# Two layers of equivariant graph message passing with node normalisation

A Trainium2 kernel in raw Bass, and a series of changes to it. Each change is traced through the code, then its result is given.

`load_and_embed` multiplies the node columns by the embedding weights on the tensor engine; the scalar engine writes `keep["rows"]` and stores `src_table`, and the vector engine writes `keep["sc"]`. `sum_over_edges` serves both layers: gpsimd gathers the source rows of 224 chunks of 7 tiles into a ring of 4 slots, the vector engine builds spread matrices from `keep["y"]`, the tensor engine sums each window of 32 nodes, and sync reads and rewrites the totals through `slab`. Between the layers `close_layer_0` combines node rows with a sine and a cosine of `keep["angle"]`, normalises them in 7 groups of 7 tiles and stores `x1_table`. Semaphores order the engines inside a block. Each function opens its own `nc.Block()`, and what an engine has waited for before its block ends holds for every engine in the next block: `sp.wait_ge(x1_stored, 16 * NG)` is what orders sync's store of `x1_table` before gpsimd's gathers from it.

## The inputs

The reference program's inputs, by name, type and shape:

~~~text
x: float32 [6250, 160]
src: int32 [200000]
dst: int32 [200000]
edge_attr_4: float32 [200000, 4]
edge_attr_8: float32 [200000, 8]
node_vec1: float32 [6250, 1]
L0_gnn_W_sc_s: float32 [64, 64]
L0_gnn_W_sc_v: float32 [32, 32]
L0_gnn_W1_s: float32 [64, 64]
L0_gnn_W1_v: float32 [32, 32]
L0_gnn_W2_s: float32 [96, 64]
L0_gnn_W2_v: float32 [96, 32]
L0_gnn_W3: float32 [96, 1]
L0_gnn_fcW1: float32 [8, 64]
L0_gnn_fcW2: float32 [64, 192]
L1_gnn_W1: float32 [64, 64]
L1_gnn_W2: float32 [32, 64]
L1_gnn_W3: float32 [64, 32]
L1_gnn_W4: float32 [32, 32]
L1_gnn_W5: float32 [32, 32]
L1_gnn_Ws: float32 [64, 64]
L1_gnn_Wv: float32 [32, 32]
~~~

## The kernel

This version passes the check below. Parts that the changes do not touch are left out, as marked.

~~~python
from contextlib import ExitStack
import numpy as np
import concourse.bass as bass
from concourse import mybir
ALU = mybir.AluOpType
ACT = mybir.ActivationFunctionType
F32 = mybir.dt.float32
I32 = mybir.dt.int32
BF16 = mybir.dt.bfloat16
AX = mybir.AxisListType
P = 128
NODES, EDGES = 6250, 200000
MUL0, MUL1 = 64, 32
D = MUL0 + 3 * MUL1
NY = 4
RAD, HID = 8, 64
WNUM = 2 * MUL0 + 2 * MUL1
CH = 7
CHUNK = CH * P
NCH = -(-EDGES // CHUNK)
RING = 4
assert NCH % RING == 0
TILES = NCH * CH
EPAD = TILES * P
WIN = P // NY
FRONT = (CH + 1) // 2
SPAN = FRONT * P
G = 7
NT = -(-NODES // P)
NG = NT // G
PAIRS = [(a, b) for b in range(3) for a in range(3)]
TERMS = len(PAIRS) - 1
K_HALF = TERMS * RAD
assert 2 * K_HALF <= P
STEP_EDGES = RING * CHUNK
SUB = RAD * STEP_EDGES // P
XT_RING = 3
assert NG * G == NT and NG % XT_RING == 1
LOOPS = NCH // RING
ROW = NY * D
BLOCKS = ROW // P
PIECE = 512
TOTAL_ROWS = (LOOPS - 1) * PIECE
BATCH = 5
EARLY, LATE = 2, (LOOPS - 1) // BATCH - 2
EARLY_NODES = EARLY * BATCH * PIECE // NY
assert TOTAL_ROWS >= (NODES + WIN) * NY
PROD = 2 * D
OUTS = (1 + D, D)
INV3, INV6 = 1 / np.sqrt(3.0), 1 / np.sqrt(6.0)
MIX = 1 / np.sqrt(MUL0 + MUL1)
C1 = np.sqrt(3.0 / (MUL0 + 2 * MUL1))
LIN_S, LIN_V = 1 / np.sqrt(MUL0), 1 / np.sqrt(MUL1)
NEIGHBORS = 10.0
EPS = 1e-5
TURN = 2 * np.pi
TURN_HI = 6.28125
TURN_MID = float(np.float32(TURN - TURN_HI))
TURN_LO = float(TURN - TURN_HI - TURN_MID)
ROUND = 1.5 * 2.0**23
PI_IN = 3.1415925
def split_in_three(nc, dve, value, rest, parts):
    nc.vector.tensor_copy(parts[:, 0, :], value)
    dve.drain()
    nc.vector.tensor_tensor(rest, value, parts[:, 0, :], ALU.subtract)
    dve.drain()
    nc.vector.tensor_copy(parts[:, 1, :], rest)
    dve.drain()
    nc.vector.tensor_tensor(rest, rest, parts[:, 1, :], ALU.subtract)
    dve.drain()
    return nc.vector.tensor_copy(parts[:, 2, :], rest)
def store_parts(eng, keep, i, b, parts, stored):
    eng.dma_start(keep["radial_parts"].rearrange("(l a p j) -> l p a j", a=3, p=P, j=SUB)[
        bass.ds(i * 3 + b, 1)].rearrange("l p a j -> (l p) a j"), parts).then_inc(stored, 16)
def load_and_embed(nc, io, keep):
    with ExitStack() as ctx:
        def sb(name, shape, dt=F32):
            return ctx.enter_context(nc.sbuf_tensor(name, shape, dt))
        def sem(name):
            return ctx.enter_context(nc.semaphore(name))
# ... lines 81 to 84 left out
        map0_scale = sb("map0_scale", [P, BLOCKS, 1])
        dst_int = sb("dst_int", [P, TILES], I32)
        dst_chunks = sb("dst_chunks", [NCH // 2, 2, CHUNK], I32)
        warm = sb("warm", [P, 1])
        raw = sb("first_raw", [P, 2 * SUB])
        rest = sb("first_rest", [P, 2 * SUB])
        parts = sb("first_parts", [P, 3, 2 * SUB], BF16)
        fc1_rows = sb("fc1_rows", [P, 2 * HID])
# ... lines 93 to 97 left out
        banks = ctx.enter_context(nc.psum_tensor("embed_banks", [P, G, 512], F32))
        embed_in = sem("embed_in")
        embed_scaled = sem("embed_scaled")
        weights_in = sem("weights_in")
        attr_in = sem("attr_in")
        xt_in = [sem(f"xt_in_slot{h}_") for h in range(XT_RING)]
        embedded = sem("embedded")
        rows_out = sem("rows_out")
        self_out = sem("self_out")
        rows_stored = sem("rows_stored")
        zeros_made = sem("zeros_made")
        chunks_in = sem("chunks_in")
        ranges_made = sem("ranges_made")
        ranges_stored = sem("ranges_stored")
        ranges_in = sem("ranges_in")
        dst_in = sem("dst_in")
        src_in = sem("src_in")
        raw_in = sem("first_raw_in")
        split = sem("first_split")
        parts_stored = sem("first_parts_stored")
        block = ctx.enter_context(nc.Block())
        weights = (("map0", keep["map0"]), ("map0_scale", map0_scale), ("fc1_rows", fc1_rows), ("fc1_masks", fc1_masks), ("fc2", keep["fc2"]),
                   ("window_nodes", keep["window_nodes"]), ("identity", keep["identity"]),
                   ("harmonic_mask", keep["harmonic_mask"]))
        @block.sync
        def _(sp):
            def load_columns(g):
                h, cols = g % XT_RING, slice(g * (G * P), (g + 1) * (G * P))
                sp.dma_start(xt_a[:, h, :], io["x_t"][0:P, cols]).then_inc(xt_in[h], 16)
                sp.dma_start(xt_b[:, h, :], io["x_t"][P:D, cols]).then_inc(xt_in[h], 16)
            def clear(k):
                rows = keep["total0"][k * (BATCH * PIECE):(k + 1) * (BATCH * PIECE), :]
                sp.dma_start(rows.rearrange("(k p r) f -> p k (r f)", p=P, r=PIECE // P),
                             keep["zeros"][:].unsqueeze(1).broadcast_to([P, BATCH, PIECE // P * D])
                             ).then_inc(keep["early_zeros"], 16)
            sp.dma_start(embed_a[:], io["embed_a"]).then_inc(embed_in, 16)
            sp.dma_start(embed_b[:], io["embed_b"]).then_inc(embed_in, 16)
            load_columns(0)
            sp.dma_start(keep["attr"][:], io["attr"]).then_inc(attr_in, 16)
            load_columns(1)
            load_columns(2)
            for name, place in weights:
                sp.dma_start(place[:], io[name]).then_inc(weights_in, 16)
            for i in range(2):
                sp.dma_start(raw[:, i * SUB:(i + 1) * SUB], io["radial"][i]).then_inc(raw_in, 16)
            for g in range(XT_RING, NG):
                sp.wait_ge(embedded, (g - XT_RING + 1) * G)
                load_columns(g)
            sp.wait_ge(split, 1)
            for i in range(2):
                for b in range(3):
                    store_parts(sp, keep, i, b, parts[:, :, i * SUB:(i + 1) * SUB], parts_stored)
            sp.wait_ge(zeros_made, 1)
            clear(0)
            sp.wait_ge(rows_stored, 16 * NG)
            for k in range(1, EARLY):
                clear(k)
            sp.wait_ge(parts_stored, 32 * 3)
        @block.tensor
        def _(pe):
            pe.wait_ge(embed_scaled, 2)
            def embed_group(g, i, h):
                pe.wait_ge(xt_in[h], i * 32 + 32)
                for t in range(G):
                    pe.wait_ge(self_out, g * G + (t + 1))
                    out = banks[:, t, 0:2 * D].rearrange("p (a f) -> p a f", a=2)
                    cols = slice(t * P, t * P + P)
                    pe.matmul(out[:, :, 0:P], xt_a[:, h, cols], embed_a[:], start=True, stop=True)
                    pe.matmul(out[:, :, P:], xt_b[:, h, cols], embed_b[:], start=True, stop=True).then_inc(embedded, 1)
            with pe.Fori(0, NG // XT_RING) as i:
                for h in range(XT_RING):
                    embed_group(i * XT_RING + h, i, h)
            embed_group(NG - 1, NG // XT_RING, 0)
        @block.scalar
        def _(act):
            act.wait_ge(zeros_made, 1)
            nc.scalar.activation(warm[:], keep["zeros"][:, 0:1], ACT.Copy)
            act.wait_ge(attr_in, 16)
            with act.Fori(0, NG) as g:
                for t in range(G):
                    n = g * G + t
                    act.wait_ge(embedded, n + 1)
                    nc.scalar.activation(keep["rows"][:, bass.ds(n, 1), :].rearrange("p t f -> p (t f)"),
                                         banks[:, t, 0:D], ACT.Copy, scale=keep["attr"][:, bass.ds(n, 1)]
                                         ).then_inc(rows_out, 1)
                act.wait_ge(rows_out, g * G + G)
                act.dma_start(keep["src_table"].rearrange("(t p) f -> p t f", p=P)[:, bass.ds(g * G, G), :],
                              keep["rows"][:, bass.ds(g * G, G), :]).then_inc(rows_stored, 16)
            act.wait_ge(rows_stored, 16 * NG)
        @block.vector
        def _(dve):
# ... lines 189 to 191 left out
            dve.wait_ge(embed_in, 32)
            nc.vector.tensor_scalar(embed_a[0:MUL0], embed_a[0:MUL0], float(LIN_S), None, ALU.mult)
            nc.vector.tensor_scalar(embed_a[MUL0:], embed_a[MUL0:], float(LIN_V), None,
                                    ALU.mult).then_inc(embed_scaled, 1)
            nc.vector.tensor_scalar(embed_b[:], embed_b[:], float(LIN_V), None, ALU.mult).then_inc(embed_scaled, 1)
            dve.wait_ge(chunks_in, 16)
            nc.vector.tensor_reduce(range_rows[:, :, 0], dst_chunks[:], AX.X, ALU.min)
            nc.vector.tensor_reduce(range_rows[:, :, 1], dst_chunks[:], AX.X, ALU.max).then_inc(ranges_made, 1)
            dve.wait_ge(attr_in, 16)
            def take_self(groups):
                with dve.Fori(*groups) as g:
                    for t in range(G):
                        n = g * G + t
                        dve.wait_ge(rows_out, n + 1)
                        nc.vector.tensor_scalar(keep["sc"][:, bass.ds(n, 1), :].rearrange("p t f -> p (t f)"),
                                                banks[:, t, D:2 * D], keep["attr"][:, bass.ds(n, 1)], None,
                                                ALU.mult).then_inc(self_out, 1)
            take_self((0, 2))
            dve.wait_ge(raw_in, 32)
            split_in_three(nc, dve, raw[:], rest[:], parts).then_inc(split, 1)
            take_self((2, 3))
            dve.wait_ge(ranges_in, 16)
# ... lines 214 to 223 left out
            for first, then in ((1 / P, -(P - 1) / (2 * P)), (1.0, ROUND), (1.0, -ROUND)):
                dve.drain()
                nc.vector.tensor_scalar(least[:, at, 0:LOOPS], least[:, at, 0:LOOPS], first, then, ALU.mult, ALU.add)
            dve.drain()
            nc.vector.tensor_copy(keep["ready"][:], least[:, at, 0:LOOPS])
# ... lines 229 to 232 left out
            dve.wait_ge(weights_in, 16 * len(weights))
            nc.vector.tensor_scalar(keep["fc2"][:], keep["fc2"][:], float(1 / np.sqrt(HID)), None, ALU.mult)
            split_in_three(nc, dve, fc1_rows[:], fc1_rest[:], fc1_parts)
            dve.drain()
            nc.vector.tensor_scalar(fc1_rows[:], fc1_parts[:, 0, :], fc1_masks[:, 0:1], None, ALU.mult)
            dve.drain()
            nc.vector.scalar_tensor_tensor(fc1_rows[:], fc1_parts[:, 1, :], fc1_masks[:, 1:2], fc1_rows[:],
                                           ALU.mult, ALU.add)
            dve.drain()
            nc.vector.scalar_tensor_tensor(keep["fc1"][:], fc1_parts[:, 2, :], fc1_masks[:, 2:3], fc1_rows[:],
                                           ALU.mult, ALU.add)
            nc.vector.tensor_tensor(keep["map0"][:], keep["map0"][:],
                                    map0_scale[:].broadcast_to([P, BLOCKS, OUTS[0]]), ALU.mult)
            dve.drain()
            nc.vector.tensor_scalar(keep["map0"][:, :, 0:1], keep["map0"][:, :, 0:1], 0.1, None, ALU.mult)
            take_self((5, NG))
        @block.gpsimd
        def _(pool):
            pool.dma_start(dst_chunks[:], io["dst_chunks"]).then_inc(chunks_in, 16)
            pool.dma_start(keep["src"][:], io["src"]).then_inc(src_in, 16)
            pool.dma_start(dst_int[:], io["dst"]).then_inc(dst_in, 16)
            pool.wait_ge(ranges_made, 1)
            pool.dma_start(keep["range_table"].rearrange("a (p q) -> (a p) q", q=4),
                           range_rows[:].rearrange("p a b -> p (a b)")).then_inc(ranges_stored, 16)
            pool.wait_ge(ranges_stored, 16)
            pool.dma_start(keep["ranges"][:], keep["range_table"].broadcast_to([P, 2 * NCH])).then_inc(ranges_in, 16)
            for part in range(2):
                if part == 0:
                    pool.wait_ge(embedded, 3 * G)
                else:
                    pool.wait_ge(rows_stored, 16 * NG)
                half = slice(part * (TILES // 2), (part + 1) * (TILES // 2))
                pool.dma_start(keep["y"][:, half, :], io["y"][:, half, :]).then_inc(keep["y_in"], 16)
            pool.wait_ge(src_in, 16)
            pool.wait_ge(dst_in, 16)
            pool.wait_ge(ranges_in, 16)
def sum_over_edges(nc, io, keep, layer, result=None):
    weighted = layer == 0
    table = keep["src_table"] if weighted else keep["x1_table"]
    total = keep["total0"] if weighted else keep["total1"]
    width = PROD if weighted else D
    with ExitStack() as ctx:
        def sb(name, shape, dt=F32):
            return ctx.enter_context(nc.sbuf_tensor(f"{name}{layer}", shape, dt))
        def sem(name):
            return ctx.enter_context(nc.semaphore(f"{name}{layer}"))
        def psum(name, shape):
            return ctx.enter_context(nc.psum_tensor(f"{name}{layer}", shape, F32))
# ... lines 281 to 295 left out
        if weighted:
            product = sb("product", [P, 2, CH, PROD])
            radial = sb("radial", [2 * K_HALF, 2, SPAN], BF16)
            raw = sb("raw", [P, SUB])
            rest = sb("rest", [P, SUB])
            parts = sb("parts", [P, 3, SUB], BF16)
            hidden = sb("hidden", [2 * HID, SPAN])
# ... lines 303 to 343 left out
        NB = len(banks_of)
        def node_counter(eng, name):
            counter = eng.alloc_register(f"{name}{layer}")
            eng.reg_mov(counter, 0)
            return counter
        def tile_of(eng, counter):
            return eng.snap(counter, min_val=0, max_val=NT - 1)
        def if_ready(eng, i, counter, work):
            ready = eng.value_load(keep["ready"][0:1, bass.ds(i, 1)])
            tile = tile_of(eng, counter)
            with eng.If(ready > tile):
                work(tile)
                eng.reg_add(counter, counter, 1)
        def if_begun(eng, begun, counter, work):
            first, tile = eng.snap(begun), tile_of(eng, counter)
            with eng.If(first > tile):
                work(tile)
                eng.reg_add(counter, counter, 1)
        def over_rest(eng, counter, *works):
            with eng.Fori(tile_of(eng, counter), NT) as tile:
                for work in works:
                    work(tile)
        def over_chunks(eng, step):
            with eng.Fori(0, NCH // RING - 1) as i:
                for h in range(RING):
                    step(i * RING + h, i, h)
            for h in range(RING):
                step(NCH - RING + h, NCH // RING - 1, h)
        def is_last(c, ahead):
            return isinstance(c, int) and c + ahead >= NCH
        def lap(i, h, ring):
            return i * (RING // ring) + (h // ring + 1)
        def bounds(eng, c, addressed=False):
            known = dict(min_val=0, max_val=NODES - 1) if addressed else {}
            lo = eng.value_load(keep["ranges"][0:1, bass.ds(c * 2, 1)], **known)
            hi = eng.value_load(keep["ranges"][0:1, bass.ds(c * 2 + 1, 1)], **known)
            return lo, hi
        def stage_indices(copy, c, h):
            copy(indices[:, h, :], keep["src"][:, bass.ds(c * CH, CH)]).then_inc(indices_ready, 1)
        @block.gpsimd
        def _(pool):
            def gather(c, h):
                pool.wait_ge(indices_ready, c + 1)
                pool.sem_inc(gathers_begun, 1)
                for k in range(CH):
                    pool.indirect_dma_start(
                        gathered[:, h, k, :], None, table,
                        bass.IndirectOffsetOnAxis(indices[:, h, k:k + 1], axis=0),
                    ).then_inc(rows_in[h], 16)
            for c in range(RING):
                gather(c, c)
            def gather_ahead(c, i, h):
                if is_last(c, RING):
                    return
                if weighted:
                    pool.wait_ge(w_used, (c + 1) * NB)
                else:
                    pool.wait_ge(chunk_summed, c + 1)
                gather(c + RING, h)
            over_chunks(pool, gather_ahead)
        @block.sync
        def _(sp):
            passes = sp.alloc_register(f"sp_passes{layer}")
            sp.reg_mov(passes, 0)
            if weighted:
                sp.wait_ge(keep["early_zeros"], 16 * EARLY)
            sp.dma_start(slab[:], total[0:P, :]).then_inc(slab_stored, 16)
            begun = node_counter(sp, "sp_begun")
            def load_node(tile):
                n = sp.snap(passes)
                sp.wait_ge(slab_stored, n * 16 + 16)
                sp.sem_inc(totals_complete, 1)
                sp.wait_ge(transposed, tile + 1)
                sp.dma_start(sums[:], total[0:NT * P * NY, :].rearrange("(t p d) f -> t p (d f)", p=P, d=NY)[
                    bass.ds(tile, 1)].rearrange("t p f -> p (t f)")).then_inc(sums_in, 16)
            def add_windows(c, early=False):
                lo, hi = bounds(sp, c, addressed=True)
                if early:
                    with sp.If(hi >= EARLY_NODES - WIN):
                        sp.wait_ge(zeros_in_loop, 16 * BATCH * LATE)
                        sp.sem_inc(late_rows_seen, 1)
                with sp.Fori(lo, hi + 1, WIN) as base:
                    n = sp.snap(passes)
                    rows = total[bass.ds(base * NY, P), :]
                    sp.wait_ge(slab_stored, n * 16 + 16)
                    sp.dma_start(slab[:], rows).then_inc(slab_in, 16)
                    sp.wait_ge(window_added, n + 2)
                    sp.dma_start(rows, slab[:]).then_inc(slab_stored, 16)
                    sp.reg_add(passes, passes, 1)
            def loop_step(i, early=False):
                if_ready(sp, i, begun, load_node)
                for h in range(RING):
                    add_windows(i * RING + h, early)
            if weighted:
                with sp.Fori(0, LATE) as i:
                    loop_step(i, early=True)
                sp.wait_ge(zeros_in_loop, 16 * BATCH * LATE)
            with sp.Fori(LATE if weighted else 0, LOOPS) as i:
                loop_step(i)
            over_rest(sp, begun, load_node)
            n = sp.snap(passes)
            sp.wait_ge(slab_stored, n * 16 + 16)
            sp.sem_inc(all_stored, 1)
        @block.tensor
        def _(pe):
            def make_hidden(c, i, h):
                pe.wait_ge(radial_in[h % 2], lap(i, h, 2) * 16)
                if not (isinstance(c, int) and c == 0):
                    pe.wait_ge(hid_active, c)
                pe.matmul(hid_bank[:, 0:SPAN], keep["fc1"][:], radial[:, h % 2, :],
                          start=True, stop=True).then_inc(hid_ready, 1)
# ... lines 455 to 472 left out
            def sum_window(h, n, made, count):
                pe.wait_ge(window_added, n + 1)
                pe.wait_ge(made, count + 1)
                for k in range(CH):
                    mm = pe.matmul(window[:, 0:width], spread[:, h % 2, k, :],
                                   product[:, h % 2, k, :] if weighted else gathered[:, h, k, :],
                                   start=(k == 0), stop=(k == CH - 1))
                mm.then_inc(window_ready, 1)
                pe.reg_add(passes, passes, 1)
            def sum_windows(c, i, h):
                if not weighted:
                    pe.wait_ge(rows_in[h], lap(i, h, RING) * (16 * CH))
                sum_window(h, pe.snap(passes), spread_ready, c)
                lo, hi = bounds(pe, c)
                with pe.If(hi - lo >= WIN):
                    with pe.Fori(lo + WIN, hi + 1, WIN):
                        sum_window(h, pe.snap(passes), more_spread, pe.snap(extra))
                        pe.reg_add(extra, extra, 1)
            def turn_node(tile):
                pe.wait_ge(sums_in, tile * 16 + 16)
                pe.wait_ge(results_out, tile + 1)
                for k in range(BLOCKS):
                    out = turn_bank[:, k * P:(k + 1) * P] if k < BLOCKS - 1 else map_bank[:, 0:P]
                    mm = pe.transpose(out, sums[:, k * P:(k + 1) * P], keep["identity"][:])
                mm.then_inc(transposed, 1)
            def map_node(tile):
                pe.wait_ge(turned_out, tile + 1)
                for k in range(BLOCKS):
                    mm = pe.matmul(results, turned[:, k * P:(k + 1) * P], node_map[:, k, :],
                                   start=(k == 0), stop=(k == BLOCKS - 1))
                mm.then_inc(mapped, 1)
# ... lines 504 to 522 left out
        def _(act):
            def turn_out(tile):
                act.wait_ge(transposed, tile + 2)
                nc.scalar.copy(turned[:, 0:512], turn_bank[:])
                nc.scalar.copy(turned[:, 512:], map_bank[:, 0:P]).then_inc(turned_out, 1)
            def take_results(tile):
                act.wait_ge(mapped, tile + 1)
                if weighted:
                    nc.scalar.copy(keep["rows"][:, bass.ds(tile, 1), :].rearrange("p t f -> p (t f)"), results[:, 1:])
                    nc.scalar.copy(keep["angle"][:, bass.ds(tile, 1)], results[:, 0:1]).then_inc(results_out, 1)
                else:
                    act.wait_ge(relus_used, tile + 1)
                    nc.scalar.activation(relus[:], results, ACT.Relu).then_inc(results_out, 1)
            begun, done = node_counter(act, "act_begun"), node_counter(act, "act_done")
            act.sem_inc(results_out, 1)
            if not weighted:
                closed = node_counter(act, "act_closed")
                def close_node(tile):
                    act.wait_ge(var_ready, tile + 1)
                    nc.scalar.activation(norm[:, 1:2], norm[:, 0:1], ACT.Sqrt).then_inc(std_ready, 1)
                    act.wait_ge(normed, tile + 1)
                    act.dma_start(result.rearrange("(t p) f -> p t f", p=P)[:, bass.ds(tile, 1), :],
                                  keep["rows"][:, bass.ds(tile, 1), :]).then_inc(result_stored, 16)
                for c in range(RING):
                    stage_indices(nc.scalar.copy, c, c)
# ... lines 548 to 561 left out
            def load_radial(i, h):
                i, h = i + h // RING, h % RING
                if h == 0 and not isinstance(i, int):
                    act.wait_ge(parts_stored, i * 48)
                at = i * (len(PAIRS) * RAD * STEP_EDGES) + h * CHUNK
                rows = keep["radial_parts"][bass.ds(at, K_HALF * STEP_EDGES)].rearrange("(k e) -> k e", e=STEP_EDGES)
                act.dma_start(radial[:, h % 2, :],
                              rows[:, 0:2 * SPAN].rearrange("k (b e) -> b k e", b=2)).then_inc(radial_in[h % 2], 16)
            load_radial(0, 0)
            load_radial(0, 1)
            def activate(c, i, h):
                if not (isinstance(c, int) and c == 0):
                    act.wait_ge(w_ready, c * NB)
                act.wait_ge(hid_ready, c + 1)
                nc.scalar.activation(hidden[:], hid_bank[:, 0:SPAN], ACT.Silu,
                                     scale=float(1 / np.sqrt(RAD))).then_inc(hid_active, 1)
                if not is_last(c, 2):
                    load_radial(i, h + 2)
            def clear(table, at):
                return act.dma_start(table[bass.ds(at, PIECE), :].rearrange("(p r) f -> p (r f)", p=P),
                                     keep["zeros"][:])
            def loop_step(i, late=False, group=None):
                if group is not None:
                    act.dma_start(keep["x"][:, bass.ds(group * G, G), :],
                                  io["x"][:, bass.ds(group * G, G), :]).then_inc(x_in, 16)
                act.dma_start(raw[:], io["radial"].rearrange("l p j -> p l j")[:, bass.ds(i + 2, 1), :].rearrange(
                    "p l j -> p (l j)")).then_inc(raw_in, 16)
# ... lines 589 to 616 left out
            act.wait_ge(next_zeros, 16 * (LOOPS - 1))
            act.wait_ge(x_in, 16 * NG)
        @block.vector
        def _(dve):
            passes = dve.alloc_register(f"dve_passes{layer}")
            dve.reg_mov(passes, 0)
            def weigh(c, i, h):
# ... lines 624 to 627 left out
                for b, tiles in enumerate(banks_of):
# ... lines 629 to 635 left out
                    for j, k in enumerate(tiles):
                        last = nc.vector.tensor_tensor(
# ... lines 638 to 641 left out
                            gathered[:, slot, k, MUL0:D].rearrange("p (c u) -> p c u", c=3).unsqueeze(1).broadcast_to(
                                [P, 2, 3, MUL1]), ALU.mult)
                    last.then_inc(w_used, 1)
            def make_spread(c, h, first, made):
# ... lines 646 to 649 left out
                nc.vector.tensor_tensor(
                    spread[:, h % 2, :, :].rearrange("p k (n d) -> p k n d", d=NY),
                    chosen[:, h % 2, :, :].unsqueeze(3).broadcast_to([P, CH, WIN, NY]),
                    keep["y"][:, bass.ds(c * CH, CH), :].unsqueeze(2).broadcast_to([P, CH, WIN, NY]),
                    ALU.mult).then_inc(made, 1)
            def first_spread(c, h):
                make_spread(c, h, keep["first_node"][:, bass.ds(c, 1)], spread_ready)
            def add_window(n):
                dve.wait_ge(slab_in, n * 16 + 16)
                dve.wait_ge(window_ready, n + 1)
                if not weighted:
                    nc.vector.tensor_tensor(slab[:], window[:, 0:D], slab[:], ALU.add).then_inc(window_added, 1)
                else:
                    nc.vector.scalar_tensor_tensor(slab[:], window[:, 0:D], keep["harmonic_mask"][:, 0:1],
                                                   slab[:], ALU.mult, ALU.add)
                    dve.drain()
                    nc.vector.scalar_tensor_tensor(slab[:], window[:, D:PROD], keep["harmonic_mask"][:, 1:2],
                                                   slab[:], ALU.mult, ALU.add).then_inc(window_added, 1)
                dve.reg_add(passes, passes, 1)
            def sum_windows(c, h):
                lo, hi = bounds(dve, c)
                add_window(dve.snap(passes))
                with dve.If(hi - lo >= WIN):
                    nc.vector.tensor_copy(base[:], keep["first_node"][:, bass.ds(c, 1)])
                    with dve.Fori(lo + WIN, hi + 1, WIN):
                        n = dve.snap(passes)
                        dve.drain()
                        nc.vector.tensor_scalar(base[:], base[:], float(WIN), None, ALU.add)
                        dve.drain()
                        make_spread(c, h, base[:], more_spread)
                        add_window(n)
                dve.sem_inc(chunk_summed, 1)
            if weighted:
                dve.wait_ge(keep["y_in"], 32)
            dve.sem_inc(window_added, 1)
            if weighted:
                dve.sem_inc(parts_stored, 48)
                for c in range(RING):
                    stage_indices(nc.vector.tensor_copy, c, c)
                weigh(0, 0, 0)
            first_spread(0, 0)
            def normalise_node(tile):
                row = keep["rows"][:, bass.ds(tile, 1), :].rearrange("p t f -> p (t f)")
                dve.wait_ge(results_out, tile + 2)
                nc.vector.scalar_tensor_tensor(row, row, 2.0, relus[:], ALU.mult, ALU.add).then_inc(relus_used, 1)
                dve.drain()
                nc.vector.bn_stats(stats6[:], row)
                dve.drain()
                nc.vector.bn_aggr(moments[:], stats6[:])
                dve.drain()
                nc.vector.tensor_scalar(norm[:, 0:1], moments[:, 1:2], EPS, None, ALU.add).then_inc(var_ready, 1)
                dve.wait_ge(std_ready, tile + 1)
                nc.vector.reciprocal(norm[:, 2:3], norm[:, 1:2])
                dve.drain()
                nc.vector.scalar_tensor_tensor(norm[:, 3:4], moments[:, 0:1], -1.0, norm[:, 2:3], ALU.mult, ALU.mult)
                dve.drain()
                nc.vector.tensor_scalar(row, row, norm[:, 2:3], norm[:, 3:4], ALU.mult, ALU.add).then_inc(normed, 1)
            def step(c, i, h):
                if not is_last(c, 1):
# ... lines 709 to 712 left out
                if weighted and h == 0 and not is_last(c, RING):
                    dve.wait_ge(raw_in, i * 16 + 16)
                    dve.wait_ge(parts_stored, i * 48 + 48)
                    split_in_three(nc, dve, raw[:], rest[:], parts).then_inc(split, 1)
                if not weighted and h == 3:
                    if_ready(dve, i, begun, normalise_node)
# ... lines 719 to 724 left out
def close_layer_0(nc, io, keep):
    with ExitStack() as ctx:
        def sb(name, shape, dt=F32):
            return ctx.enter_context(nc.sbuf_tensor(name, shape, dt))
        def sem(name):
            return ctx.enter_context(nc.semaphore(name))
# ... lines 731 to 734 left out
        angles = sb("angles", [P, 2, NT])
        sines = sb("sines", [P, 2, NT])
        sine_attr = sb("sine_attr", [P, NT])
        stats6 = sb("row_stats6", [P, G, 6])
        stats2 = sb("row_stats2", [P, G, 2])
        stats = sb("row_stats", [P, NT, 2])
        norm = sb("row_norm", [P, 4, NT])
        mid_s = sb("mid_s", [MUL0, ROW])
        mid_v = sb("mid_v", [MUL1, 3, ROW])
        end_s = sb("end_s", [MUL0, MUL0])
        end_v = sb("end_v", [MUL1, MUL1])
        map1_scale = sb("map1_scale", [P, BLOCKS, 4])
        warm = sb("warm_root", [P, 1])
        mix_banks = ctx.enter_context(nc.psum_tensor("mix_banks", [P, 2, 512], F32))
        mids_in = sem("mids_in")
        mixed = sem("mixed")
        angles_ready = sem("angles_ready")
        sines_ready = sem("sines_ready")
        var_ready = sem("row_var_ready")
        std_ready = sem("row_std_ready")
        shift_ready = sem("shift_ready")
        normed = sem("rows_normed")
        x1_stored = sem("x1_stored")
        block = ctx.enter_context(nc.Block())
        def row(place, n):
            return place[:, bass.ds(n, 1), :].rearrange("p t f -> p (t f)")
        def rows_of(place, g):
            return place[:, bass.ds(g * G, G), :].rearrange("p t f -> p (t f)")
        @block.sync
        def _(sp):
            for place, name in ((mid_s, "mid_s"), (mid_v, "mid_v"), (end_s, "end_s"), (end_v, "end_v"),
                                (map1_scale, "map1_scale")):
                sp.dma_start(place[:], io[name]).then_inc(mids_in, 16)
            with sp.Fori(0, NG) as g:
                sp.wait_ge(normed, g + 1)
                sp.dma_start(keep["x1_table"].rearrange("(t p) f -> p t f", p=P)[:, bass.ds(g * G, G), :],
                             keep["rows"][:, bass.ds(g * G, G), :]).then_inc(x1_stored, 16)
            sp.wait_ge(x1_stored, 16 * NG)
        @block.tensor
        def _(pe):
            pe.wait_ge(mids_in, 16 * 5)
            for k in range(BLOCKS):
                cols = slice(k * P, (k + 1) * P)
                pe.matmul(mix_banks[:, 0, k * MUL0:(k + 1) * MUL0], mid_s[:, cols], end_s[:], start=True, stop=True)
                for c in range(3):
                    at = (k * 3 + c) * MUL1
                    mm = pe.matmul(mix_banks[:, 1, at:at + MUL1], mid_v[:, c, cols], end_v[:], start=True, stop=True)
            mm.then_inc(mixed, 1)
        @block.scalar
        def _(act):
            act.wait_ge(angles_ready, 1)
            nc.scalar.activation(sines[:], angles[:], ACT.Sin).then_inc(sines_ready, 1)
            nc.scalar.activation(warm[:], keep["zeros"][:, 0:1], ACT.Sqrt)
            def root(g):
                act.wait_ge(var_ready, g + 1)
                at = bass.ds(g * G, G)
                nc.scalar.activation(norm[:, 1, at], norm[:, 0, at], ACT.Sqrt).then_inc(std_ready, 1)
            def normalise(g):
                act.wait_ge(shift_ready, g + 1)
                for t in range(G):
                    n = g * G + t
                    ins = nc.scalar.activation(row(keep["rows"], n), row(keep["rows"], n), ACT.Identity,
                                               bias=norm[:, 3, bass.ds(n, 1)], scale=norm[:, 2, bass.ds(n, 1)])
                ins.then_inc(normed, 1)
            with act.Fori(0, NG) as g:
                root(g)
                normalise(g)
        @block.vector
        def _(dve):
            vv = nc.vector
            vv.tensor_tensor(ang[:], keep["angle"][:], keep["attr"][:], ALU.mult)
            dve.drain()
            vv.tensor_scalar(turns[:], ang[:], float(1 / TURN), ROUND, ALU.mult, ALU.add)
            dve.drain()
            vv.tensor_scalar(turns[:], turns[:], -ROUND, None, ALU.add)
            for part in (TURN_HI, TURN_MID, TURN_LO):
                dve.drain()
                vv.scalar_tensor_tensor(ang[:], turns[:], -part, ang[:], ALU.mult, ALU.add)
            dve.drain()
            vv.tensor_scalar(below[:], ang[:], float(np.pi / 2), float(-TURN), ALU.is_gt, ALU.mult)
            vv.tensor_scalar(angles[:, 1, :], ang[:], float(np.pi / 2), None, ALU.add)
            vv.tensor_scalar(angles[:, 0, :], ang[:], PI_IN, -PI_IN, ALU.min, ALU.max)
            dve.drain()
            vv.tensor_tensor(angles[:, 1, :], angles[:, 1, :], below[:], ALU.add)
            dve.drain()
            vv.tensor_scalar(angles[:, 1, :], angles[:, 1, :], PI_IN, -PI_IN, ALU.min,
                             ALU.max).then_inc(angles_ready, 1)
            dve.wait_ge(sines_ready, 1)
            vv.tensor_tensor(sine_attr[:], sines[:, 0, :], keep["attr"][:], ALU.mult)
            dve.drain()
            def add(g):
                for part, factor, rest in ((keep["rows"], sine_attr[:, :], x), (keep["sc"], sines[:, 1, :], keep["rows"])):
                    for t in range(G):
                        n = g * G + t
                        vv.scalar_tensor_tensor(row(keep["rows"], n), row(part, n), factor[:, bass.ds(n, 1)],
                                                row(rest, n), ALU.mult, ALU.add)
                    dve.drain()
            def take_stats(g):
                for t in range(G):
                    vv.bn_stats(stats6[:, t, :], row(keep["rows"], g * G + t))
                dve.drain()
                for t in range(G):
                    vv.bn_aggr(stats2[:, t, :], stats6[:, t, :])
                dve.drain()
                at = bass.ds(g * G, G)
                vv.tensor_copy(stats[:, at, :], stats2[:])
                vv.tensor_scalar(norm[:, 0, at], stats2[:, :, 1], EPS, None, ALU.add).then_inc(var_ready, 1)
            def make_shift(g):
                at = bass.ds(g * G, G)
                dve.wait_ge(std_ready, g + 1)
                vv.reciprocal(norm[:, 2, at], norm[:, 1, at])
                dve.drain()
                vv.scalar_tensor_tensor(norm[:, 3, at], stats[:, at, 0], -1.0, norm[:, 2, at],
                                        ALU.mult, ALU.mult).then_inc(shift_ready, 1)
            add(0)
            take_stats(0)
            with dve.Fori(0, NG - 1) as g:
                add(g + 1)
                make_shift(g)
                take_stats(g + 1)
            dve.wait_ge(mixed, 1)
            vv.tensor_tensor(keep["map1"][:, :, 0:MUL0],
                             mix_banks[:, 0, 0:BLOCKS * MUL0].rearrange("p (k f) -> p k f", k=BLOCKS),
                             map1_scale[:, :, 0:1].broadcast_to([P, BLOCKS, MUL0]), ALU.mult)
            vv.tensor_tensor(keep["map1"][:, :, MUL0:].rearrange("p k (c u) -> p k c u", c=3),
                             mix_banks[:, 1, 0:BLOCKS * 3 * MUL1].rearrange("p (k c u) -> p k c u", k=BLOCKS, c=3),
                             map1_scale[:, :, 1:].unsqueeze(3).broadcast_to([P, BLOCKS, 3, MUL1]), ALU.mult)
            make_shift(NG - 1)
def build(nc, io, out):
    with ExitStack() as ctx:
        def sb(name, shape, dt=F32):
            return ctx.enter_context(nc.sbuf_tensor(name, shape, dt))
        keep = {
            "rows": sb("rows", [P, NT, D]),
            "sc": sb("self_rows", [P, NT, D]),
            "x": sb("x_rows", [P, NT, D]),
            "angle": sb("angle", [P, NT]),
            "attr": sb("node_attr", [P, NT]),
            "src": sb("edge_src", [P, TILES + CH], I32),
            "dst": sb("edge_dst", [P, TILES]),
            "y": sb("edge_y", [P, TILES, NY]),
# ... lines 876 to 886 left out
            "y_in": ctx.enter_context(nc.semaphore("y_in")),
            "early_zeros": ctx.enter_context(nc.semaphore("early_zeros")),
            "radial_parts": nc.dram_tensor("radial_parts", ((LOOPS + 1) * len(PAIRS) * P * SUB,), BF16,
                                           kind="Internal").ap(),
            "src_table": nc.dram_tensor("src_table", (NT * P, D), F32, kind="Internal").ap(),
            "x1_table": nc.dram_tensor("x1_table", (NT * P, D), F32, kind="Internal").ap(),
            "total0": nc.dram_tensor("total0", (TOTAL_ROWS, D), F32, kind="Internal").ap(),
            "total1": nc.dram_tensor("total1", (TOTAL_ROWS, D), F32, kind="Internal").ap(),
            "range_table": nc.dram_tensor("range_table", (1, 2 * NCH), I32, kind="Internal").ap(),
# ... lines 896 to 900 left out
def kernel(**inputs):
# ... lines 902 to 905 left out
    def by_node(a):
        full = np.zeros((NT * P, a.shape[1]), a.dtype)
        full[:NODES] = a
        return np.ascontiguousarray(full.reshape(NT, P, -1).transpose(1, 0, 2))
    def by_edge(a, fill=0):
        full = np.full((EPAD, a.shape[1]), fill, a.dtype)
        full[:EDGES] = a
        return full
    def in_tiles(a):
        return np.ascontiguousarray(a.reshape(TILES, P, -1).transpose(1, 0, 2))
    def by_component(a):
        v = a[:, MUL0:].reshape(len(a), MUL1, 3).transpose(0, 2, 1)
        return np.concatenate([a[:, :MUL0], v.reshape(len(a), 3 * MUL1)], axis=1)
    def scalars(d):
        return slice(d * D, d * D + MUL0)
    def vectors(d, c):
        at = d * D + MUL0 + c * MUL1
        return slice(at, at + MUL1)
    def in_blocks(a):
        return np.ascontiguousarray(a.reshape(BLOCKS, P, -1).transpose(1, 0, 2))
# ... lines 926 to 958 left out
    for half in range(2):
        fc1_rows[half, :, half] = np.tile(f["L0_gnn_fcW1"], (TERMS, 1))
# ... lines 961 to 992 left out
    io = {name: nc.dram_tensor(f"in_{name}", a.shape, mybir.dt.from_np(a.dtype), kind="ExternalInput").ap()
          for name, a in arrays.items()}
    out = nc.dram_tensor("out_rows", (NT * P, D), F32, kind="ExternalOutput").ap()
# ... lines 996 to 1001 left out
~~~

## The check

Each version is built for the chip and then run in the instruction-level simulator with its race detector on. The run must end, and the outputs must be finite and agree with the reference within bounds. A version can fail by a data race (a PSUM bank conflict among them), a semaphore race, a deadlock, NaN or inf, wrong values, a read of memory that it has not written, or a refusal by the build. The simulator fills memory that was never written with NaN and refuses most reads of bytes that still belong to an earlier tile.

## Change 1, to the kernel above

~~~diff
--- before.py
+++ after.py
@@ -112,6 +112,7 @@
         ranges_in = sem("ranges_in")
         dst_in = sem("dst_in")
         src_in = sem("src_in")
+        y_front_in = sem("y_front_in")
         raw_in = sem("first_raw_in")
         split = sem("first_split")
         parts_stored = sem("first_parts_stored")
@@ -152,6 +153,7 @@
             sp.wait_ge(rows_stored, 16 * NG)
             for k in range(1, EARLY):
                 clear(k)
+            sp.dma_start(keep["y"][:, TILES // 2:, :], io["y"][:, TILES // 2:, :]).then_inc(keep["y_in"], 16)
             sp.wait_ge(parts_stored, 32 * 3)
         @block.tensor
         def _(pe):
@@ -256,13 +258,9 @@
                            range_rows[:].rearrange("p a b -> p (a b)")).then_inc(ranges_stored, 16)
             pool.wait_ge(ranges_stored, 16)
             pool.dma_start(keep["ranges"][:], keep["range_table"].broadcast_to([P, 2 * NCH])).then_inc(ranges_in, 16)
-            for part in range(2):
-                if part == 0:
-                    pool.wait_ge(embedded, 3 * G)
-                else:
-                    pool.wait_ge(rows_stored, 16 * NG)
-                half = slice(part * (TILES // 2), (part + 1) * (TILES // 2))
-                pool.dma_start(keep["y"][:, half, :], io["y"][:, half, :]).then_inc(keep["y_in"], 16)
+            pool.wait_ge(embedded, 3 * G)
+            pool.dma_start(keep["y"][:, 0:TILES // 2, :], io["y"][:, 0:TILES // 2, :]).then_inc(y_front_in, 16)
+            pool.wait_ge(y_front_in, 16)
             pool.wait_ge(src_in, 16)
             pool.wait_ge(dst_in, 16)
             pool.wait_ge(ranges_in, 16)
@@ -680,7 +678,7 @@
                         add_window(n)
                 dve.sem_inc(chunk_summed, 1)
             if weighted:
-                dve.wait_ge(keep["y_in"], 32)
+                dve.wait_ge(keep["y_in"], 16)
             dve.sem_inc(window_added, 1)
             if weighted:
                 dve.sem_inc(parts_stored, 48)
@@ -750,6 +748,7 @@
         mixed = sem("mixed")
         angles_ready = sem("angles_ready")
         sines_ready = sem("sines_ready")
+        self_weighted = sem("self_weighted")
         var_ready = sem("row_var_ready")
         std_ready = sem("row_std_ready")
         shift_ready = sem("shift_ready")
@@ -796,9 +795,19 @@
                     ins = nc.scalar.activation(row(keep["rows"], n), row(keep["rows"], n), ACT.Identity,
                                                bias=norm[:, 3, bass.ds(n, 1)], scale=norm[:, 2, bass.ds(n, 1)])
                 ins.then_inc(normed, 1)
-            with act.Fori(0, NG) as g:
+            def weigh_self(g):
+                for t in range(G):
+                    n = g * G + t
+                    ins = nc.scalar.activation(row(keep["sc"], n), row(keep["sc"], n), ACT.Copy,
+                                               scale=sines[:, 1, bass.ds(n, 1)])
+                ins.then_inc(self_weighted, 1)
+            weigh_self(0)
+            with act.Fori(0, NG - 1) as g:
+                weigh_self(g + 1)
                 root(g)
                 normalise(g)
+            root(NG - 1)
+            normalise(NG - 1)
         @block.vector
         def _(dve):
             vv = nc.vector
@@ -823,12 +832,14 @@
             vv.tensor_tensor(sine_attr[:], sines[:, 0, :], keep["attr"][:], ALU.mult)
             dve.drain()
             def add(g):
-                for part, factor, rest in ((keep["rows"], sine_attr[:, :], x), (keep["sc"], sines[:, 1, :], keep["rows"])):
-                    for t in range(G):
-                        n = g * G + t
-                        vv.scalar_tensor_tensor(row(keep["rows"], n), row(part, n), factor[:, bass.ds(n, 1)],
-                                                row(rest, n), ALU.mult, ALU.add)
-                    dve.drain()
+                for t in range(G):
+                    n = g * G + t
+                    vv.scalar_tensor_tensor(row(keep["rows"], n), row(keep["rows"], n), sine_attr[:, bass.ds(n, 1)],
+                                            row(x, n), ALU.mult, ALU.add)
+                dve.drain()
+                dve.wait_ge(self_weighted, g + 1)
+                vv.tensor_tensor(rows_of(keep["rows"], g), rows_of(keep["rows"], g), rows_of(keep["sc"], g), ALU.add)
+                dve.drain()
             def take_stats(g):
                 for t in range(G):
                     vv.bn_stats(stats6[:, t, :], row(keep["rows"], g * G + t))
~~~

The change splits the `keep["y"]` load between the sync and gpsimd queues under `y_in` and `y_front_in`, and moves the `keep["sc"]` scaling in `close_layer_0` to the scalar engine. Two things are to be checked: whether both halves of `keep["y"]` have landed before `make_spread` reads them, and whether `sines` is fully written before `weigh_self(0)` reads it as `scale`.

`TILES` is 1568, so the halves of `keep["y"]` are tiles 0 to 783 and 784 to 1567. The front DMA alone raises `y_front_in`, and gpsimd waits for its 16 before the block ends. The rear DMA on sync is the only one that raises `y_in`, and `dve.wait_ge(keep["y_in"], 16)` stands before `first_spread(0, 0)`. Each count belongs to one DMA, so both halves have landed before `make_spread` reads them.

`nc.scalar.activation(sines[:], angles[:], ACT.Sin).then_inc(sines_ready, 1)` writes `sines`. The next scalar instruction fills `warm`, and then `weigh_self(0)` reads `sines[:, 1, bass.ds(n, 1)]` as `scale`. `dve.wait_ge(sines_ready, 1)` holds only the vector engine. The scalar engine's next wait is in `root(0)`, behind `weigh_self(0)` and `weigh_self(1)`.

Queue order does not stand in for that wait: the Trainium skill's page "VectorE: DVE Perf Modes" reports that AWS's compiler treats a same-engine read-after-write as needing a semaphore. The `warm` activation in between carries no wait, so the first read of `sines` is unordered against the `ACT.Sin` write, which is a data race.

Verdict: it fails with a data race.

Result: the version failed with a data race.

~~~text
RaceCondition: Single-core race (core 0)
READ(sines) without proper synchronization with prior op WRITE(sines) which is Activation instruction #1029, but this READ is only synchronized with Activation instructions through #1028.
Prior Instruction I-3830 : ACT Activation wait:S[angles_ready]>=1 out=[dt.float32@sines_set:[[98, 128], [1, 98]]] in=[dt.float32@angles_set:[[98, 128], [1, 98]], 0, 1, 0] func=ActivationFunctionType.Sin  update:S[sines_ready]++1
Current Instruction I-3832 : ACT Activation out=[dt.float32@self_rows_set:[[7840, 128], [1, 160]]] in=[dt.float32@self_rows_set:[[7840, 128], [1, 160]], 0, dt.float32@sines_set+49:[[98, 128], [1, 1]], 0] func=ActivationFunctionType.Copy 
~~~

## Change 2, to the kernel above

~~~diff
--- before.py
+++ after.py
@@ -680,7 +680,7 @@
                         add_window(n)
                 dve.sem_inc(chunk_summed, 1)
             if weighted:
-                dve.wait_ge(keep["y_in"], 32)
+                dve.wait_ge(keep["y_in"], 16)
             dve.sem_inc(window_added, 1)
             if weighted:
                 dve.sem_inc(parts_stored, 48)
~~~

The change lowers the count of `keep["y_in"]` that the vector engine awaits in layer 0 from 32 to 16. Two things are to be checked: whether a count of 16 on `y_in` guarantees the part of `keep["y"]` that `first_spread(0, 0)` reads, and whether every later read in `make_spread` is ordered after the DMA of the second half.

gpsimd issues both DMAs into `keep["y"]`, and each raises `keep["y_in"]` by 16: tiles 0 to 783 first, tiles 784 to 1567 after the wait on `rows_stored`. `first_spread(0, 0)` reads tiles 0 to 6. The Trainium skill's page "DMA: Bandwidth & Descriptors" says the 16 engines finish independently, so while both DMAs are in flight a count of 16 may mix them and does not by itself settle the first half.

`weigh(0, 0, 0)` stands ahead of `first_spread(0, 0)` and reads `gathered[:, slot, k, MUL0:D]`. The gathers that fill `gathered` report through `.then_inc(rows_in[h], 16)`, and the kernel, unchanged there, has this read ordered behind them. gpsimd issues them after both `y` DMAs. On gpsimd's path, the same page states, all 16 engines post the increment, each as a write that lands after every earlier write of its engine. A finished gather therefore means that both halves have landed.

The vector queue is strict FIFO, so every later `make_spread`, including chunk 112 where the second half begins, follows that `weigh` and reads loaded tiles.

Verdict: it passes the check.

Result: the version passed the check.

## Change 3, on top of change 2

~~~diff
--- before.py
+++ after.py
@@ -112,6 +112,7 @@
         ranges_in = sem("ranges_in")
         dst_in = sem("dst_in")
         src_in = sem("src_in")
+        y_front_in = sem("y_front_in")
         raw_in = sem("first_raw_in")
         split = sem("first_split")
         parts_stored = sem("first_parts_stored")
@@ -152,6 +153,7 @@
             sp.wait_ge(rows_stored, 16 * NG)
             for k in range(1, EARLY):
                 clear(k)
+            sp.dma_start(keep["y"][:, TILES // 2:, :], io["y"][:, TILES // 2:, :]).then_inc(keep["y_in"], 16)
             sp.wait_ge(parts_stored, 32 * 3)
         @block.tensor
         def _(pe):
@@ -256,13 +258,9 @@
                            range_rows[:].rearrange("p a b -> p (a b)")).then_inc(ranges_stored, 16)
             pool.wait_ge(ranges_stored, 16)
             pool.dma_start(keep["ranges"][:], keep["range_table"].broadcast_to([P, 2 * NCH])).then_inc(ranges_in, 16)
-            for part in range(2):
-                if part == 0:
-                    pool.wait_ge(embedded, 3 * G)
-                else:
-                    pool.wait_ge(rows_stored, 16 * NG)
-                half = slice(part * (TILES // 2), (part + 1) * (TILES // 2))
-                pool.dma_start(keep["y"][:, half, :], io["y"][:, half, :]).then_inc(keep["y_in"], 16)
+            pool.wait_ge(embedded, 3 * G)
+            pool.dma_start(keep["y"][:, 0:TILES // 2, :], io["y"][:, 0:TILES // 2, :]).then_inc(y_front_in, 16)
+            pool.wait_ge(y_front_in, 16)
             pool.wait_ge(src_in, 16)
             pool.wait_ge(dst_in, 16)
             pool.wait_ge(ranges_in, 16)
@@ -750,6 +748,7 @@
         mixed = sem("mixed")
         angles_ready = sem("angles_ready")
         sines_ready = sem("sines_ready")
+        self_weighted = sem("self_weighted")
         var_ready = sem("row_var_ready")
         std_ready = sem("row_std_ready")
         shift_ready = sem("shift_ready")
@@ -796,9 +795,20 @@
                     ins = nc.scalar.activation(row(keep["rows"], n), row(keep["rows"], n), ACT.Identity,
                                                bias=norm[:, 3, bass.ds(n, 1)], scale=norm[:, 2, bass.ds(n, 1)])
                 ins.then_inc(normed, 1)
-            with act.Fori(0, NG) as g:
+            def weigh_self(g):
+                for t in range(G):
+                    n = g * G + t
+                    ins = nc.scalar.activation(row(keep["sc"], n), row(keep["sc"], n), ACT.Copy,
+                                               scale=sines[:, 1, bass.ds(n, 1)])
+                ins.then_inc(self_weighted, 1)
+            act.wait_ge(sines_ready, 1)
+            weigh_self(0)
+            with act.Fori(0, NG - 1) as g:
+                weigh_self(g + 1)
                 root(g)
                 normalise(g)
+            root(NG - 1)
+            normalise(NG - 1)
         @block.vector
         def _(dve):
             vv = nc.vector
@@ -823,12 +833,14 @@
             vv.tensor_tensor(sine_attr[:], sines[:, 0, :], keep["attr"][:], ALU.mult)
             dve.drain()
             def add(g):
-                for part, factor, rest in ((keep["rows"], sine_attr[:, :], x), (keep["sc"], sines[:, 1, :], keep["rows"])):
-                    for t in range(G):
-                        n = g * G + t
-                        vv.scalar_tensor_tensor(row(keep["rows"], n), row(part, n), factor[:, bass.ds(n, 1)],
-                                                row(rest, n), ALU.mult, ALU.add)
-                    dve.drain()
+                for t in range(G):
+                    n = g * G + t
+                    vv.scalar_tensor_tensor(row(keep["rows"], n), row(keep["rows"], n), sine_attr[:, bass.ds(n, 1)],
+                                            row(x, n), ALU.mult, ALU.add)
+                dve.drain()
+                dve.wait_ge(self_weighted, g + 1)
+                vv.tensor_tensor(rows_of(keep["rows"], g), rows_of(keep["rows"], g), rows_of(keep["sc"], g), ALU.add)
+                dve.drain()
             def take_stats(g):
                 for t in range(G):
                     vv.bn_stats(stats6[:, t, :], row(keep["rows"], g * G + t))
~~~

The change loads the halves of `keep["y"]` from two queues under `y_front_in` and `y_in`, and has the scalar engine scale `keep["sc"]` after a wait on `sines_ready`. Two things are to be checked: whether the waits on `y_front_in` and `y_in` together cover all of `keep["y"]` before `make_spread`, and whether `self_weighted` orders each group's `weigh_self` before `add` reads it.

The front DMA fills tiles 0 to 783 and alone raises `y_front_in`; gpsimd waits for its 16 before the block ends. The rear DMA on sync fills tiles 784 to 1567 and is now the only one that raises `y_in`, so the 16 that `dve.wait_ge(keep["y_in"], 16)` awaits is its full count. Together they cover all 1568 tiles before `first_spread(0, 0)`. gpsimd no longer waits for `rows_stored`, but `act.wait_ge(rows_stored, 16 * NG)` still closes the scalar program, so `src_table` is complete before the gathers.

`act.wait_ge(sines_ready, 1)` puts the `ACT.Sin` write before `weigh_self(0)`. The last of 7 activations in `weigh_self(g)` raises `self_weighted`, and the scalar queue is strict FIFO. `add(g)` waits for `g + 1` before it reads `rows_of(keep["sc"], g)`. One call ahead of the loop and six inside give 7 increments for the 7 calls of `add`.

No circle forms: `weigh_self(g + 1)` precedes `root(g)`, so `add(g + 1)` is fed before `make_shift(g)` needs `std_ready`. The trailing `root(NG - 1)` and `normalise(NG - 1)` bring `normed` to 7.

Verdict: it passes the check.

Result: the version passed the check.
